# Phase C depthwise taps: paired channel-tile schedule, one work buffer per tile parity, and early centre taps moved from VectorE to ScalarE

A Trainium2 kernel in raw Bass, reviewed for correctness before it was run.

## The reference

~~~python
import numpy as np
import jax
import jax.numpy as jnp
def _softmax(x, axis=-1):
    return jax.nn.softmax(x, axis=axis)
def _gelu(x):
    return jax.nn.gelu(x, approximate=True)
def _silu(x):
    return jax.nn.silu(x)
def _sigmoid(x):
    return jax.nn.sigmoid(x)
def _layernorm(x, axis=-1, eps=1e-05):
    m = jnp.mean(x, axis=axis, keepdims=True)
    v = jnp.var(x, axis=axis, keepdims=True)
    return (x - m) / jnp.sqrt(v + eps)
def _scatter_add(tgt, idx, src, axis=0):
    return tgt.at[idx].add(src)
def _segment_sum(src, seg, n):
    return jax.ops.segment_sum(src, seg, n)
kernel_name = 'mk_conv_preact_d2_conv_nchw512_r2_31fa46'
def setup_inputs(seed: int=0):
    np.random.seed(seed)
    _w = jnp.asarray
    def _rec_inputs():
        import jax
        import jax.numpy as jnp
        _gk = jax.random.key(seed)
        x = -0.0003929 + 0.9999 * jax.random.normal(jax.random.fold_in(_gk, 1), (8, 256, 32, 32), jnp.float32)
        return x
    x = _rec_inputs()
    def _L0_conv_setup():
        import jax, jax.numpy as jnp
        import numpy as np
        from jax import lax
        K = 5
        WIN = (1, 1, K, K)
        PAD = ((0, 0), (0, 0), (K // 2, K // 2), (K // 2, K // 2))
        T_POOL = 0.9
        def _conv(x, w, b, pad, dil=(1, 1), groups=1):
            y = lax.conv_general_dilated(x, w, (1, 1), pad, rhs_dilation=dil, dimension_numbers=('NCHW', 'OIHW', 'NCHW'), feature_group_count=groups)
            return y + b[None, :, None, None]
        def _cbs(x, w, b):
            return jax.nn.silu(_conv(x, w, b, ((0, 0), (0, 0))))
        def _maxpool(x):
            return lax.reduce_window(x, -jnp.inf, lax.max, WIN, (1, 1, 1, 1), PAD)
        def _sumpool(x):
            return lax.reduce_window(x, 0.0, lax.add, WIN, (1, 1, 1, 1), PAD)
        def _tmaxavg(x):
            return T_POOL * _maxpool(x) + (1.0 - T_POOL) * (_sumpool(x) / (K * K))
        def _rwpool(x):
            c = lax.stop_gradient(jnp.max(x))
            e = jnp.exp(x - c)
            return _sumpool(e * x) / (_sumpool(e) + 1e-06)
        key = jax.random.key(seed)
        ks = jax.random.split(key, 16)
        B, C1, H, W = (8, 256, 32, 32)
        c_ = C1 // 2
        c4 = c_ * 4
        C2 = 256
        f32 = jnp.float32
        def w(k, shape):
            return jax.random.normal(k, shape, f32) * 0.02
        return {'x': jax.random.normal(ks[0], (B, C1, H, W), f32), 'w_sta': w(ks[1], (c_, C1, 1, 1)), 'b_sta': jnp.zeros((c_,), f32), 'w_cv1': w(ks[2], (C2, c4, 1, 1)), 'b_cv1': jnp.zeros((C2,), f32), 'w_cv2': w(ks[3], (C2, c4, 1, 1)), 'b_cv2': jnp.zeros((C2,), f32), 'w_cvend': w(ks[4], (C2, c4, 1, 1)), 'b_cvend': jnp.zeros((C2,), f32), 'w_dwh': w(ks[5], (c4, 1, 1, 3)), 'b_dwh': jnp.zeros((c4,), f32), 'w_dwv': w(ks[6], (c4, 1, 3, 1)), 'b_dwv': jnp.zeros((c4,), f32), 'w_ddwh': w(ks[7], (c4, 1, 1, 3)), 'b_ddwh': jnp.zeros((c4,), f32), 'w_ddwv': w(ks[8], (c4, 1, 3, 1)), 'b_ddwv': jnp.zeros((c4,), f32), 'w_c1': w(ks[9], (c4, c4, 1, 1)), 'b_c1': jnp.zeros((c4,), f32)}
    _L0_conv_all = _L0_conv_setup()
    _L0_conv_in = {k: v for k, v in _L0_conv_all.items() if k in ('w_sta', 'b_sta', 'w_cv1', 'b_cv1', 'w_cv2', 'b_cv2', 'w_cvend', 'b_cvend', 'w_dwh', 'b_dwh', 'w_dwv', 'b_dwv', 'w_ddwh', 'b_ddwh', 'w_ddwv', 'b_ddwv', 'w_c1', 'b_c1')}
    del _L0_conv_all
    def _L1_conv_setup():
        import jax, jax.numpy as jnp
        import numpy as np
        DIM = 256
        key = jax.random.key(seed)
        k1, k2, k3 = jax.random.split(key, 3)
        x = jax.random.normal(k1, (4, DIM, 32, 32), dtype=jnp.float32)
        w1 = jax.random.normal(k2, (DIM, DIM), dtype=jnp.float32) * DIM ** (-0.5)
        w2 = jax.random.normal(k3, (DIM, DIM), dtype=jnp.float32) * DIM ** (-0.5)
        return {'x': x, 'w1': w1, 'w2': w2}
    _L1_conv_all = _L1_conv_setup()
    _L1_conv_in = {k: v for k, v in _L1_conv_all.items() if k in ('w1', 'w2')}
    del _L1_conv_all
    return {'x': x, 'L0_conv_w_sta': _L0_conv_in['w_sta'], 'L0_conv_b_sta': _L0_conv_in['b_sta'], 'L0_conv_w_cv1': _L0_conv_in['w_cv1'], 'L0_conv_b_cv1': _L0_conv_in['b_cv1'], 'L0_conv_w_cv2': _L0_conv_in['w_cv2'], 'L0_conv_b_cv2': _L0_conv_in['b_cv2'], 'L0_conv_w_cvend': _L0_conv_in['w_cvend'], 'L0_conv_b_cvend': _L0_conv_in['b_cvend'], 'L0_conv_w_dwh': _L0_conv_in['w_dwh'], 'L0_conv_b_dwh': _L0_conv_in['b_dwh'], 'L0_conv_w_dwv': _L0_conv_in['w_dwv'], 'L0_conv_b_dwv': _L0_conv_in['b_dwv'], 'L0_conv_w_ddwh': _L0_conv_in['w_ddwh'], 'L0_conv_b_ddwh': _L0_conv_in['b_ddwh'], 'L0_conv_w_ddwv': _L0_conv_in['w_ddwv'], 'L0_conv_b_ddwv': _L0_conv_in['b_ddwv'], 'L0_conv_w_c1': _L0_conv_in['w_c1'], 'L0_conv_b_c1': _L0_conv_in['b_c1'], 'L1_conv_w1': _L1_conv_in['w1'], 'L1_conv_w2': _L1_conv_in['w2']}
def reference(x, L0_conv_w_sta, L0_conv_b_sta, L0_conv_w_cv1, L0_conv_b_cv1, L0_conv_w_cv2, L0_conv_b_cv2, L0_conv_w_cvend, L0_conv_b_cvend, L0_conv_w_dwh, L0_conv_b_dwh, L0_conv_w_dwv, L0_conv_b_dwv, L0_conv_w_ddwh, L0_conv_b_ddwh, L0_conv_w_ddwv, L0_conv_b_ddwv, L0_conv_w_c1, L0_conv_b_c1, L1_conv_w1, L1_conv_w2):
    import jax
    import jax.numpy as jnp
    def _L0_conv_ref(x, w_sta, b_sta, w_cv1, b_cv1, w_cv2, b_cv2, w_cvend, b_cvend, w_dwh, b_dwh, w_dwv, b_dwv, w_ddwh, b_ddwh, w_ddwv, b_ddwv, w_c1, b_c1):
        import jax, jax.numpy as jnp
        import numpy as np
        from jax import lax
        K = 5
        WIN = (1, 1, K, K)
        PAD = ((0, 0), (0, 0), (K // 2, K // 2), (K // 2, K // 2))
        T_POOL = 0.9
        def _conv(x, w, b, pad, dil=(1, 1), groups=1):
            y = lax.conv_general_dilated(x, w, (1, 1), pad, rhs_dilation=dil, dimension_numbers=('NCHW', 'OIHW', 'NCHW'), feature_group_count=groups)
            return y + b[None, :, None, None]
        def _cbs(x, w, b):
            return jax.nn.silu(_conv(x, w, b, ((0, 0), (0, 0))))
        def _maxpool(x):
            return lax.reduce_window(x, -jnp.inf, lax.max, WIN, (1, 1, 1, 1), PAD)
        def _sumpool(x):
            return lax.reduce_window(x, 0.0, lax.add, WIN, (1, 1, 1, 1), PAD)
        def _tmaxavg(x):
            return T_POOL * _maxpool(x) + (1.0 - T_POOL) * (_sumpool(x) / (K * K))
        def _rwpool(x):
            c = lax.stop_gradient(jnp.max(x))
            e = jnp.exp(x - c)
            return _sumpool(e * x) / (_sumpool(e) + 1e-06)
        x_aux = _cbs(x, w_sta, b_sta)
        y1 = [x_aux]
        y2 = [x_aux]
        for _ in range(3):
            y1.append(_tmaxavg(y1[-1]))
            y2.append(_rwpool(y2[-1]))
        y = jnp.concatenate([_cbs(jnp.concatenate(y1, 1), w_cv1, b_cv1), _cbs(jnp.concatenate(y2, 1), w_cv2, b_cv2)], 1)
        C = y.shape[1]
        a = _conv(y, w_dwh, b_dwh, ((0, 0), (1, 1)), groups=C)
        a = _conv(a, w_dwv, b_dwv, ((1, 1), (0, 0)), groups=C)
        a = _conv(a, w_ddwh, b_ddwh, ((0, 0), (2, 2)), dil=(1, 2), groups=C)
        a = _conv(a, w_ddwv, b_ddwv, ((2, 2), (0, 0)), dil=(2, 1), groups=C)
        a = _conv(a, w_c1, b_c1, ((0, 0), (0, 0)))
        return _cbs(y * a, w_cvend, b_cvend)
    def _L1_conv_ref(x, w1, w2):
        import jax, jax.numpy as jnp
        import numpy as np
        DIM = 256
        b, c, h, w = x.shape
        scale = c ** (-0.5)
        f = x.reshape(b, c, h * w).transpose(0, 2, 1)
        q = jnp.einsum('bnc,dc->bnd', f, w1)
        attn = jnp.einsum('bnd,bmd->bnm', q, f) * scale
        attn = jax.nn.softmax(attn, axis=-1)
        v = jnp.einsum('bnc,dc->bnd', f, w2)
        mixed = jnp.einsum('bnm,bmd->bnd', attn, v)
        return mixed.transpose(0, 2, 1).reshape(b, c, h, w)
    def _gn(v, G=32, eps=1e-05):
        B_, C_, H_, W_ = v.shape
        g = v.reshape(B_, G, C_ // G, H_, W_)
        m = jnp.mean(g, axis=(2, 3, 4), keepdims=True)
        s = jnp.var(g, axis=(2, 3, 4), keepdims=True)
        return ((g - m) / jnp.sqrt(s + eps)).reshape(v.shape)
    def _ln_c(v, eps=1e-06):
        m = jnp.mean(v, axis=1, keepdims=True)
        s = jnp.var(v, axis=1, keepdims=True)
        return (v - m) / jnp.sqrt(s + eps)
    def _ln_t(v, eps=1e-05):
        m = jnp.mean(v, axis=-1, keepdims=True)
        s = jnp.var(v, axis=-1, keepdims=True)
        return (v - m) / jnp.sqrt(s + eps)
    def _to_tokens(v):
        B_, C_, H_, W_ = v.shape
        return v.reshape(B_, C_, H_ * W_).transpose(0, 2, 1)
    def _from_tokens(t, like):
        B_, C_, H_, W_ = like.shape
        return t.transpose(0, 2, 1).reshape(B_, C_, H_, W_)
    x = x + _L0_conv_ref(_gn(x), L0_conv_w_sta, L0_conv_b_sta, L0_conv_w_cv1, L0_conv_b_cv1, L0_conv_w_cv2, L0_conv_b_cv2, L0_conv_w_cvend, L0_conv_b_cvend, L0_conv_w_dwh, L0_conv_b_dwh, L0_conv_w_dwv, L0_conv_b_dwv, L0_conv_w_ddwh, L0_conv_b_ddwh, L0_conv_w_ddwv, L0_conv_b_ddwv, L0_conv_w_c1, L0_conv_b_c1)
    x = x + _L1_conv_ref(_gn(x), L1_conv_w1, L1_conv_w2)
    return x
_drawn_inputs = setup_inputs
def setup_inputs(seed=0):
    import zlib
    import numpy as np
    out = dict(_drawn_inputs(seed))
    spreads = {'L0_conv_b_sta': (0.0, 0.8),
     'L0_conv_b_cv1': (0.0, 0.8),
     'L0_conv_b_cv2': (0.0, 0.8),
     'L0_conv_b_cvend': (0.0, 2.0),
     'L0_conv_b_dwh': (0.0, 2.0),
     'L0_conv_b_dwv': (0.0, 0.8),
     'L0_conv_b_ddwh': (0.0, 0.8),
     'L0_conv_b_ddwv': (0.0, 0.8),
     'L0_conv_b_c1': (0.0, 0.8)}
    factors = {'L0_conv_w_sta': 8.0,
     'L0_conv_w_cv1': 8.0,
     'L0_conv_w_cv2': 8.0,
     'L0_conv_w_cvend': 8.0,
     'L0_conv_w_dwh': 8.0,
     'L0_conv_w_dwv': 8.0,
     'L0_conv_w_ddwh': 8.0,
     'L0_conv_w_ddwv': 8.0,
     'L0_conv_w_c1': 8.0,
     'L1_conv_w1': 30.069,
     'L1_conv_w2': 5.953}
    for name, (base, spread) in spreads.items():
        noise = np.random.default_rng([zlib.crc32(name.encode()), seed]).standard_normal(out[name].shape)
        drawn = base * np.exp(spread * noise) if base else spread * noise
        out[name] = jnp.asarray(drawn.astype(out[name].dtype))
    for name, factor in factors.items():
        out[name] = (out[name] * factor).astype(out[name].dtype)
    return out
~~~

## The kernel before

This version passed the check below.

Parts that the change does not touch are left out, as marked.

~~~python
import concourse.bass as bass
from concourse import mybir
from contextlib import ExitStack
F32 = mybir.dt.float32
F32R = mybir.dt.float32r
ALU = mybir.AluOpType
ACT = mybir.ActivationFunctionType
AX = mybir.AxisListType.X
RMAX = bass.bass_isa.ReduceOp.max
P = 128
B = 8
C = 256
CT = C // P
H = W = 32
N = H * W
HALF = 512
C4 = 512
KT = C4 // P
LEVELS = 3
WP = W + 4
GROUP = C // 32
T_POOL = 0.9
K2 = 25
LOWEST = -3.4028235e38
STAGES = 4
COLUMNS = {"b_sta": 1, "b_cv1": CT, "b_cv2": CT, "b_cvend": CT, "b_c1": KT,
           "taps": STAGES * KT * 3, "b_taps": STAGES * KT}
SPLIT = {"w1": (CT, C), "w2": (CT, C), "cvend": (KT, C), "c1": (KT, C4), "cv2": (KT, C)}
EXP_LN, SILU = "natural_log_exp_and_others", "silu_and_others"
# ... lines 30 to 34 left out
class Steps:
    def __init__(self, eng, counted, image, k=0):
        self.eng, self.counted, self.image, self.k = eng, counted, image, k
    def did(self, ins):
        self.k += 1
        ins.then_inc(self.counted.sem, 1)
    def wait(self):
        self.eng.wait_ge(self.counted.sem, self.counted.at(self.image, self.k))
MIX = 7
def wait(eng, sig, image, k):
    eng.wait_ge(sig.sem, sig.at(image, k))
def image2d(ap):
    return ap.rearrange("p (h w) -> p h w", w=W)
class Chain:
    def __init__(self, ctx, nc):
        def sb(name, shape):
            return ctx.enter_context(nc.sbuf_tensor(name, shape, F32))
        def counted(name, per):
            return Signal(ctx.enter_context(nc.semaphore("chain_" + name)), per)
# ... lines 54 to 68 left out
        self.borders = ctx.enter_context(nc.semaphore("chain_borders"))
        self.gate = ctx.enter_context(nc.semaphore("chain_gate"))
# ... lines 71 to 100 left out
    def box_sums_end(self, pool, i, level):
# ... lines 102 to 104 left out
        self.add(own, self.sum_b[:, :, :], self.sum_b[:, :, :], self.tall_sum[:, 4:H + 4])
    def add(self, own, out, in0, in1, first=False):
        if not first:
            own.wait()
# ... lines 109 to 141 left out
class Pooled:
    ORDER = (0, 2, 1, 3)
    def __init__(self, ctx, nc, levels, chain):
        self.nc, self.chain = nc, chain
        self.second = ctx.enter_context(nc.sbuf_tensor("pooled", [P, N], F32))
        self.shared = ctx.enter_context(nc.sbuf_tensor("q_all", [P, KT, N], F32R))
        self.other = None
        self.second_in = Signal(ctx.enter_context(nc.semaphore("pooled_second_in")), 16)
        self.others_in = Signal(ctx.enter_context(nc.semaphore("pooled_others_in")), 16)
        self.stored = [ctx.enter_context(nc.semaphore(f"stored{u}")) for u in range(2)]
        self.hi_done = Signal(ctx.enter_context(nc.semaphore("pooled_hi")), KT)
        self.lo_done = Signal(ctx.enter_context(nc.semaphore("pooled_lo")), KT)
# ... lines 154 to 166 left out
    def split_hi(self, act, i, n):
        k = self.ORDER[n]
        if k:
            wait(act, self.second_in if k == 2 else self.others_in, i, 16)
        self.nc.scalar.copy(image2d(self.hi(k)), self.raw(k)).then_inc(self.hi_done.sem, 1)
    def split_lo(self, dve, i, n):
# ... lines 173 to 176 left out
def phase_a(nc, x, w, consts, keep, levels, rmc, box, chain, pooled):
    with ExitStack() as ctx:
        def sb(name, shape, dt=F32):
            return ctx.enter_context(nc.sbuf_tensor(name, shape, dt))
        def sem(name):
            return ctx.enter_context(nc.semaphore(name))
# ... lines 183 to 198 left out
        ps = ctx.enter_context(nc.psum_tensor("ps_a", [P, 2, N], F32))
        ps_mean = ctx.enter_context(nc.psum_tensor("ps_mean", [P, HALF], F32))
        ps_var = ctx.enter_context(nc.psum_tensor("ps_var", [P, HALF], F32))
# ... lines 202 to 245 left out
        def _(act):
            loads = [(keep["group"][:, :], consts["group"]), (w_sta[:, :, :], rows("sta")),
                     (keep["columns"][:, :], w["columns"]), (keep["ident"][:, :], consts["ident"])]
            for dst, src in loads:
                act.dma_start(dst, src).then_inc(sta_in, 16)
            nc.scalar.preload_act_table_set(SILU)
            act.wait_ge(sta_in, 16 * len(loads))
# ... lines 253 to 316 left out
        def _(dve):
# ... lines 318 to 323 left out
            def deviations(g):
# ... lines 325 to 332 left out
                dve.wait_ge(dev_done, 3 * g + 1)
                nc.vector.tensor_tensor(dev[:, part], dev[:, part], dev[:, part], ALU.mult).then_inc(dev_done, 1)
                dve.wait_ge(dev_done, 3 * g + 2)
                nc.vector.tensor_tensor(spread[:, part], dev[:, part], mv[:, part, 1], ALU.add).then_inc(dev_done, 1)
                dve.wait_ge(var_done, g + 1)
                nc.vector.tensor_scalar(spread[:, part], ps_var[:, part], 1e-5, None, ALU.add).then_inc(eps_done, 1)
            def shifts(g):
                part = of_group(g)
                dve.wait_ge(rstd_done, g + 2)
                nc.vector.scalar_tensor_tensor(shift[:, part], ps_mean[:, part], -1.0, rstd[:, part], ALU.mult, ALU.mult).then_inc(shift_done, 1)
                dve.wait_ge(shift_done, g + 1)
            def normalise(n):
                u = n % 2
                dve.wait_ge(sta_done, n + 1)
                for t in range(CT):
                    at = n * CT + t
                    nc.vector.tensor_scalar(xn[:, u, t], x_all[:, n, t], rstd[:, at:at + 1], shift[:, at:at + 1],
                                            ALU.mult, ALU.add).then_inc(xn_done, 1)
            def maximum(n):
                dve.wait_ge(stem_done, n + 3)
# ... lines 353 to 377 left out
def phase_b(nc, keep, levels, rmc, box, chain, pooled):
    with ExitStack() as ctx:
        def sb(name, shape, dt=F32):
            return ctx.enter_context(nc.sbuf_tensor(name, shape, dt))
        def sem(name):
            return ctx.enter_context(nc.semaphore("b_" + name))
# ... lines 384 to 397 left out
        ps_t = ctx.enter_context(nc.psum_tensor("ps_t", [P, 2, N], F32))
        ps_e = ctx.enter_context(nc.psum_tensor("ps_e", [P, N], F32))
        ps_ey = ctx.enter_context(nc.psum_tensor("ps_ey", [P, N], F32))
# ... lines 401 to 410 left out
        block = ctx.enter_context(nc.Block())
        def images(eng, head, step, tail, unroll_final=False):
            def level_of(level, final):
                def one(h, u, m=None):
# ... lines 415 to 419 left out
                else:
                    one(0, 0, 0)
                    with eng.Fori(0, B // 2 - 2) as h:
                        one(h, 1)
                        one(h + 1, 0)
                    for m in range(B - 3, B):
                        one(m // 2, m % 2, m)
                tail(level, level * (B // 2) + B // 2, final)
            with eng.Fori(0, LEVELS - 1) as level:
                level_of(level, False)
            level_of(LEVELS - 1, True)
        @block.sync
        def _(sp):
# ... lines 433 to 446 left out
            def step(level, q, h, u, m, behind, ahead, final):
                if m is None or m < (B - 4 if final else B - 2):
                    load(q + 2, u)
                if final and m == 3:
                    sp.wait_ge(stored[0], 16 * ((B // 2) * LEVELS + 1))
                    pooled.load_others(sp, 0)
# ... lines 453 to 458 left out
        def _(pe):
# ... lines 460 to 466 left out
            def box_sum(out, hi, lo, lo_ready):
                rows, bank = P // W, HALF // W
                started = set()
                for part in (hi, lo):
                    if part is lo:
                        pe.wait_ge(*lo_ready)
                    for k in range(N // P):
                        first, end = max(rows * k - 2, 0), min(rows * k + rows + 2, H)
                        for b in range(first // bank, (end - 1) // bank + 1):
                            r0, r1 = max(first, b * bank), min(end, (b + 1) * bank)
                            c0 = (r0 - (rows * k - 2)) * W
                            last = nc.tensor.matmul(out[:, r0 * W:r1 * W], part[:, k * P:(k + 1) * P],
                                                    box[:, c0:c0 + (r1 - r0) * W], start=(b not in started),
                                                    stop=(part is lo and k == N // P - 1), skip_group_check=True)
                            started.add(b)
                return last
            def sum_e(q, u):
# ... lines 484 to 505 left out
        def _(act):
# ... lines 507 to 530 left out
            def step(level, q, h, u, m, behind, ahead, final):
# ... lines 532 to 536 left out
                if m == B - 3:
                    chain.average(act, 0, level)
                if m == B - 2 and not final:
                    chain.pad_next(act, 0, level + 1)
            nc.scalar.preload_act_table_set(EXP_LN)
# ... lines 542 to 544 left out
        def _(pool):
# ... lines 546 to 558 left out
            def step(level, q, h, u, m, behind, ahead, final):
# ... lines 560 to 563 left out
                if m == 0:
                    chain.box_sums_end(pool, 0, level)
                if m == B - 2 and not final:
                    chain.box_sums_start(pool, 0, level + 1)
            pool.sem_inc(ey_lo_done, 2)
# ... lines 569 to 571 left out
        def _(dve):
            def product(q, u):
                n = q * 2 + u
                dve.wait_ge(exp_done, n + 1)
                dve.wait_ge(ey_lo_done, n + 1)
                nc.vector.tensor_tensor(ey[:, u], ps_t[:, u], e[:, u], ALU.mult).then_inc(ey_done, 1)
            def residual(q, u):
                n = q * 2 + u
                dve.wait_ge(r_done, n * 2 + 2)
                dve.wait_ge(y_done, n + 1)
                nc.vector.scalar_tensor_tensor(newton[:, u], ps_e[:, :], 1e-6, r[:, u], ALU.add, ALU.mult).then_inc(newton_done, 1)
            def improve(q, u):
                n = q * 2 + u
                dve.wait_ge(newton_done, n * 2 + 3)
                nc.vector.scalar_tensor_tensor(newton[:, u], newton[:, u], 2.0, r[:, u], ALU.subtract, ALU.mult).then_inc(newton_done, 1)
            def divide(q, u):
                n = q * 2 + u
                dve.wait_ge(newton_done, n * 2 + 4)
                dve.wait_ge(sum_ey_done, n + 3)
                dve.wait_ge(stored[u], q * 16 + 16 * (B // 2))
                nc.vector.scalar_tensor_tensor(y_out[:, u], newton[:, u], -1.0, ps_ey[:, :], ALU.mult, ALU.mult).then_inc(y_done, 1)
            def maximum(q, h, u):
                dve.wait_ge(y_done, q * 2 + u + 3)
# ... lines 595 to 600 left out
            def step(level, q, h, u, m, behind, ahead, final):
# ... lines 602 to 607 left out
                if m == 0:
                    chain.column_maxima(dve, 0, level)
                if behind and not final:
                    maximum(q - 1 + u, h - 1 + u, 1 - u)
                if m == B - 3:
                    chain.mixture(dve, 0, level)
            def tail(level, q, final):
                divide(q - 1, 1)
                if not final:
                    maximum(q - 1, B // 2 - 1, 1)
            dve.sem_inc(ey_done, 2)
# ... lines 619 to 622 left out
def kept_tensors(ctx, nc):
    shapes = {"ident": [P, P], "group": [P, P], "cv1": [P, KT, C],
              "columns": [P, sum(COLUMNS.values())], "minus_half": [P, B * CT]}
    keep = {k: ctx.enter_context(nc.sbuf_tensor("k_" + k, v, F32)) for k, v in shapes.items()}
    at = 0
    for k, n in COLUMNS.items():
        keep[k] = keep["columns"][:, at:at + n]
        at += n
    keep["taps"] = keep["taps"].rearrange("p (s t k) -> p s t k", s=STAGES, t=KT)
    keep["b_taps"] = keep["b_taps"].rearrange("p (s t) -> p s t", s=STAGES)
    for k, (tiles, cols) in SPLIT.items():
        for part in ("_hi", "_lo"):
            keep[k + part] = ctx.enter_context(nc.sbuf_tensor("k_" + k + part, [P, tiles, cols], F32R))
# ... lines 636 to 652 left out
BEFORE, TILES = 7, N // P
ORDER = (2, 3, 0, 1)
def phase_c(nc, x, out, keep, levels, chain, pooled):
    with ExitStack() as ctx:
        def sb(name, shape, dt=F32):
            return ctx.enter_context(nc.sbuf_tensor(name, shape, dt))
        def signal(name, per, credit=0):
            return Signal(ctx.enter_context(nc.semaphore("c_" + name)), per, credit)
        y = sb("y", [P, KT, N])
        a = sb("a", [P, KT, N])
        x1 = sb("x1", [P, CT, N])
        f_all = sb("f_all", [P, KT, N], F32R)
        q_all = pooled.shared
# ... lines 666 to 685 left out
        slots = [ctx.enter_context(nc.psum_tensor(f"slot{n}", [P, N], F32)) for n in range(3)]
        ps_o = ctx.enter_context(nc.psum_tensor("ps_o", [P, HALF], F32))
        ps_ot = ctx.enter_context(nc.psum_tensor("ps_ot", [P, HALF], F32))
# ... lines 689 to 691 left out
        y_ready = signal("y_ready", KT)
        taps_centre = signal("taps_centre", KT * STAGES)
        taps = signal("taps", 2 * KT * STAGES)
        a_hi_done = signal("a_hi", KT)
        a_lo_done = signal("a_lo", KT)
# ... lines 697 to 725 left out
        stats_gate = ctx.enter_context(nc.semaphore("c_gate"))
        block = ctx.enter_context(nc.Block())
        x_v = x.rearrange("b (t p) h w -> b p t (h w)", p=P)
        out_v = out.rearrange("b (t p) h w -> b p t (h w)", p=P)
        def steps(eng, step):
            step(0, True, False, True)
            with eng.Fori(1, B - 1) as i:
                step(i, True, True, True)
            step(B - 1, True, True, False)
            step(B, False, True, False)
        def slot_uses(conv, attn):
            uses = [("cv", k) for k in range(2 * CT)] if conv else []
            if attn:
                uses += [("qv", k) for k in range(4)] + [("s", 0)]
                for t in range(TILES):
                    uses += [("s", t + 1)] * (t + 1 < TILES) + [("t", t)]
            return uses + ([("c1", k) for k in range(KT)] + [("ce", k) for k in range(CT)] if conv else [])
        def slot_plan(conv, attn):
            first = 1 if attn else 0
            return {use: slots[(first + n) % 3] for n, use in enumerate(slot_uses(conv, attn))}
        def schedule(attn):
            if attn:
                return [(c, s) for c in range(KT) for s in range(STAGES)]
            return [(0, 0), (0, 1), (1, 0), (0, 2), (1, 1), (0, 3), (1, 2), (2, 0),
                    (1, 3), (2, 1), (3, 0), (2, 2), (3, 1), (2, 3), (3, 2), (3, 3)]
        def stage(n, attn):
            c, s = schedule(attn)[n]
            if attn or c % 2 == 0:
                w0, w1 = chain.work_a[:, 0:N], chain.work_b[:, :]
            else:
                w0, w1 = x1[:, 0], x1[:, 1]
            c = ORDER[c]
            src, dst = ((y[:, c], w0), (w0, w1), (w1, w0), (w0, a[:, c]))[s]
            return c, s, src, dst
        def finished(c, s, attn):
            return 2 * schedule(attn).index((c, s)) + 2
        def wait_before(eng, i, n, attn):
            c, s = schedule(attn)[n]
            if s:
                wait(eng, taps, i, finished(c, s - 1, attn))
            else:
                wait(eng, y_ready, i, c + 1)
                if c > (0 if attn else 1):
                    wait(eng, taps, i, finished(c - (1 if attn else 2), STAGES - 1, attn))
        @block.sync
        def _(sp):
            def load_chain(i):
                sp.dma_start(chain.stem[:, :], levels[i]).then_inc(chain.loaded.sem, 16)
            def step(i, conv, attn, chained):
                if chained:
                    wait(sp, chain.padded, i, 2)
                    if attn:
                        wait(sp, turned, i - 2, TILES)
                    load_chain(i + 1)
                    wait(sp, pooled.lo_done, i, 2)
                    pooled.load_second(sp, i + 1)
                if attn:
                    wait(sp, result, i - 1, TILES)
                    sp.dma_start(out_v[i - 1], x1[:, :, :]).then_inc(stored.sem, 16)
                    wait(sp, stored, i - 1, 16)
                if conv and not attn:
                    wait(sp, taps, i, 2 * KT * STAGES)
                if conv:
                    sp.dma_start(x1[:, :, :], x_v[i]).then_inc(x_loaded.sem, 16)
                if chained:
                    wait(sp, c1, i, KT)
                    pooled.load_others(sp, i + 1)
            for u in range(2):
                sp.wait_ge(pooled.stored[u], 16 * (B // 2) * (LEVELS + 1))
            steps(sp, step)
        @block.gpsimd
        def _(pool):
            def inputs_lo(i, n):
                k = ORDER[n]
                wait(pool, a_hi_done, i, n + 1)
                nc.gpsimd.tensor_tensor(a_lo[:, k], a[:, k], a_hi[:, k].bitcast(F32), ALU.subtract).then_inc(a_lo_done.sem, 1)
            def box_sums(i, level):
                chain.box_sums_start(pool, i, level)
                chain.box_sums_end(pool, i, level)
            def step(i, conv, attn, chained):
                if attn:
                    wait(pool, norm, i - 1, 4)
                    nc.gpsimd.tensor_tensor(rstd[:, :], spread[:, :], keep["minus_half"][:, 0:CT], ALU.pow).then_inc(rstd_done.sem, 1)
                if attn and conv:
                    for t in range(CT):
                        wait(pool, f_hi_done, i - 1, t + 1)
                        nc.gpsimd.tensor_tensor(f_lo[:, t], a[:, t], f_hi[:, t].bitcast(F32), ALU.subtract).then_inc(f_lo_done.sem, 1)
                if chained:
                    wait(pool, chain.done, i, MIX * LEVELS)
                if chained and attn:
                    box_sums(i + 1, 0)
                if conv:
                    for n in range(KT):
                        inputs_lo(i, n)
                        if not attn and n == 0:
                            chain.box_sums_start(pool, i + 1, 0)
                        if not attn and n == 1:
                            chain.box_sums_end(pool, i + 1, 0)
                if chained:
# ... lines 825 to 828 left out
        def _(pe):
            def released(use, i, own):
                kind, k = use
                image = i if own else i - 1
                return {"cv": (y_ready, image, k + 1), "c1": (gated, image, k + 1), "ce": (ended, image, k + 1),
                        "qv": (qv_lo, i - 1, k + 1), "s": (prob_done, i - 1, k + 1), "t": (pt_lo_done, i - 1, k + 1)}[kind]
            def step(i, conv, attn, chained):
                uses, slots_of = slot_uses(conv, attn), slot_plan(conv, attn)
                def claim(kind, k):
# ... lines 838 to 842 left out
                    return slots_of[kind, k]
                def cv1(m, between=None):
                    slot = claim("cv", CT + m)
                    for h in range(2):
                        for k in range(KT):
                            if m == 0 and h == 0 and k:
                                wait(pe, chain.done, i, MIX * k)
                            rows = chain.wide[:, k, h * (H // 2):(h + 1) * (H // 2), 2:2 + W]
                            last = nc.tensor.matmul(slot[:, h * HALF:(h + 1) * HALF], keep["cv1"][:, k, cols(m)], rows,
                                                    start=(k == 0), stop=(k == KT - 1))
                        if h == 0 and between:
                            between()
                    last.then_inc(cv.sem, 1)
                def cols(m):
# ... lines 857 to 878 left out
                def c1_alone():
                    ms = range(KT - 1)
                    slot = [claim("c1", m) for m in ms]
                    for n, k in enumerate(ORDER):
                        for part, (name, inputs, done) in enumerate((("c1_hi", a_hi, a_hi_done), ("c1_lo", a_hi, a_hi_done),
                                                                     ("c1_hi", a_lo, a_lo_done))):
                            wait(pe, done, i, n + 1)
                            for m in ms:
                                for h in range(2):
                                    hs = slice(h * HALF, (h + 1) * HALF)
                                    last = nc.tensor.matmul(slot[m][:, hs], keep[name][:, k, cols(m)], inputs[:, k, hs],
                                                            start=(n == 0 and part == 0), stop=(n == KT - 1 and part == 2))
                                if n == KT - 1 and part == 2:
                                    last.then_inc(c1.sem, 1)
                def split_product(out, pairs, lo_ready=None):
                    parts = [(lh, rh) for lh, ll, rh, rl in pairs] + [(ll, rh) for lh, ll, rh, rl in pairs] \
                        + [(lh, rl) for lh, ll, rh, rl in pairs]
                    for n, (lhs, rhs) in enumerate(parts):
                        if n == 2 * len(pairs) and lo_ready:
                            lo_ready()
                        last = nc.tensor.matmul(out, lhs, rhs, start=(n == 0), stop=(n == len(parts) - 1))
# ... lines 900 to 936 left out
                if conv:
                    cv2(0)
                    cv2(1)
                    wait(pe, chain.padded, i, 1)
                    cv1(0, between=means if attn else None)
                elif attn:
                    means()
# ... lines 944 to 947 left out
                if attn:
# ... lines 949 to 965 left out
                    for t in range(TILES):
                        if t + 1 < TILES:
                            score(t + 1)
                        if t > 1:
                            turn_back(t - 2)
                        if t and t + 1 < TILES:
                            mix(t - 1)
                        turn(t)
# ... lines 974 to 977 left out
                if conv:
                    if not attn:
                        c1_alone()
                    for m in range(0 if attn else KT - 1, KT):
                        product_split("c1", m, "c1", tiles_of(a_hi), tiles_of(a_lo), c1, ORDER, when(a_hi_done), when(a_lo_done))
                    for m in range(CT):
                        product_split("ce", m, "cvend", tiles_of(y_hi), tiles_of(y_lo), cvend, range(KT), when(y_hi_done), when(y_lo_done))
            pe.sem_inc(turned.sem, TILES)
            steps(pe, step)
        @block.scalar
        def _(act):
            def step(i, conv, attn, chained):
                def silu_cv(k):
                    c = ORDER[k]
                    wait(act, cv, i, k + 1)
                    bias = keep["b_cv1"][:, c:c + 1] if c < CT else keep["b_cv2"][:, c - CT:c - CT + 1]
                    nc.scalar.activation(y[:, c], slots_of["cv", k][:, :], ACT.Silu, bias=bias).then_inc(y_ready.sem, 1)
                def centre_tap(n):
                    c, s, src, dst = stage(n, attn)
                    wait_before(act, i, n, attn)
                    if attn and n == 2 * STAGES + 3:
                        wait(act, f_lo_done, i - 1, CT)
                    nc.scalar.activation(dst, src, ACT.Identity, scale=keep["taps"][:, s, c, 1:2],
                                         bias=keep["b_taps"][:, s, c:c + 1]).then_inc(taps_centre.sem, 1)
                def exponent(t):
                    wait(act, maxed, i - 1, t + 1)
                    if t:
                        wait(act, turned, i - 1, t)
                    elif chained:
                        wait(act, chain.padded, i + 1, 2)
                    nc.scalar.activation(prob[:, :], slots_of["s", t][:, :], ACT.Exp, bias=minus_max[:, t:t + 1],
                                         accum_out=row_sum[:, t:t + 1]).then_inc(prob_done.sem, 1)
                def turned_hi(t):
                    wait(act, turned, i - 1, t + 1)
                    nc.scalar.copy(pt_hi[:, t % 2], slots_of["t", t][:, :]).then_inc(pt_hi_done.sem, 1)
                def inputs_hi(n):
                    wait(act, taps, i, finished(n, STAGES - 1, attn))
                    nc.scalar.copy(a_hi[:, ORDER[n]], a[:, ORDER[n]]).then_inc(a_hi_done.sem, 1)
                def gated_hi(m):
                    wait(act, gated, i, m + 1)
                    nc.scalar.copy(y_hi[:, m], y[:, m]).then_inc(y_hi_done.sem, 1)
                def scale_mixed(t):
                    wait(act, pv, i - 1, t + 1)
                    wait(act, inverse, i - 1, t + 1)
                    nc.scalar.activation(mixed[:, t % 2], ps_o[:, 0:C], ACT.Copy, scale=row_inv[:, t:t + 1]).then_inc(mixed_done.sem, 1)
                slots_of = slot_plan(conv, attn)
                if conv and not attn:
                    for n, (c, s) in enumerate(schedule(attn)):
                        if s == 0:
                            silu_cv(c)
                        centre_tap(n)
                        if (c, s) == (KT - 1, 0):
                            chain.pad_first(act, i + 1)
                        if s == STAGES - 1 and c:
                            inputs_hi(c - 1)
                elif conv:
                    silu_cv(0)
                    silu_cv(1)
                if attn:
                    for t in range(CT):
                        wait(act, norm, i - 1, 6)
                        nc.scalar.activation(a[:, t], x1[:, t], ACT.Identity, scale=rstd[:, t:t + 1],
                                             bias=shift[:, t:t + 1]).then_inc(f_done.sem, 1)
                        wait(act, f_done, i - 1, t + 1)
                        nc.scalar.copy(f_hi[:, t], a[:, t]).then_inc(f_hi_done.sem, 1)
                if conv and attn:
                    silu_cv(2)
                    silu_cv(3)
                if attn:
                    for k in range(4):
                        wait(act, qv, i - 1, k + 1)
                        src = slots_of["qv", k][:, :]
                        if k < 2:
                            nc.scalar.activation(q_hi[:, k], src, ACT.Copy, scale=C ** -0.5).then_inc(qv_hi.sem, 1)
                        else:
                            nc.scalar.copy(v_all[:, k - 2], src).then_inc(qv_hi.sem, 1)
                if chained and attn:
                    wait(act, cv, i, 2 * CT)
                    chain.pad_first(act, i + 1)
                if attn:
                    if conv:
                        centre_tap(BEFORE)
                    for t in range(TILES):
                        if t > 1:
                            scale_mixed(t - 2)
                        if t:
                            turned_hi(t - 1)
                        exponent(t)
                        if t == TILES - 1:
                            turned_hi(t)
                        if conv and BEFORE + t + 1 < KT * STAGES:
                            centre_tap(BEFORE + t + 1)
                    if conv:
                        inputs_hi(0)
# ... lines 1072 to 1093 left out
                if conv:
                    for m in range(CT):
                        wait(act, cvend, i, m + 1)
                        nc.scalar.activation(a[:, m], slots_of["ce", m][:, :], ACT.Silu, bias=keep["b_cvend"][:, m:m + 1]).then_inc(ended.sem, 1)
                        if chained and m == 0:
                            pooled.split_hi(act, i + 1, 2)
                            pooled.split_hi(act, i + 1, 3)
                if chained:
                    chain.average(act, i + 1, LEVELS - 1)
            for n in range(KT):
                pooled.split_hi(act, 0, n)
            steps(act, step)
        @block.vector
        def _(dve):
            def step(i, conv, attn, chained):
                def outer_taps(n):
                    c, s, src, dst = stage(n, attn)
                    if attn and n < BEFORE:
                        wait_before(dve, i, n, attn)
                        nc.vector.tensor_scalar(dst, src, keep["taps"][:, s, c, 1:2], keep["b_taps"][:, s, c:c + 1],
                                                ALU.mult, ALU.add).then_inc(taps_centre.sem, 1)
                    wait(dve, taps_centre, i, n + 1)
                    src, dst = image2d(src), image2d(dst)
                    d = 1 if s < 2 else 2
                    for k, tap in ((0, 0), (1, 2)):
                        if tap == 0:
                            far, near = slice(d, W), slice(0, W - d)
                        else:
                            far, near = slice(0, W - d), slice(d, W)
                        o, u = (dst[:, :, far], src[:, :, near]) if s % 2 == 0 else (dst[:, far], src[:, near])
                        if k:
                            wait(dve, taps, i, 2 * n + 1)
                        nc.vector.scalar_tensor_tensor(o, u, keep["taps"][:, s, c, tap:tap + 1], o, ALU.mult, ALU.add).then_inc(taps.sem, 1)
                def turned_lo(t):
                    wait(dve, pt_hi_done, i - 1, t + 1)
                    nc.vector.tensor_tensor(pt_lo[:, t % 2], slots_of["t", t][:, :], pt_hi[:, t % 2].bitcast(F32),
# ... lines 1130 to 1136 left out
                def add_attention(t):
                    wait(dve, back, i - 1, t + 1)
                    part = x1[:, :, t * P:(t + 1) * P]
                    nc.vector.tensor_tensor(part, ps_ot[:, 0:C].rearrange("p (d n) -> p d n", d=CT), part, ALU.add).then_inc(result.sem, 1)
                def gate(m):
                    wait(dve, c1, i, m + 1)
                    nc.vector.scalar_tensor_tensor(y[:, m], slots_of["c1", m][:, :], keep["b_c1"][:, m:m + 1], y[:, m],
                                                   ALU.add, ALU.mult).then_inc(gated.sem, 1)
                def gated_lo(m):
                    wait(dve, y_hi_done, i, m + 1)
                    nc.vector.tensor_tensor(y_lo[:, m], y[:, m], y_hi[:, m].bitcast(F32), ALU.subtract).then_inc(y_lo_done.sem, 1)
                def add_l0(m):
                    wait(dve, x_loaded, i, 16)
                    wait(dve, ended, i, m + 1)
                    nc.vector.tensor_tensor(x1[:, m], a[:, m], x1[:, m], ALU.add).then_inc(added.sem, 1)
                    wait(dve, added, i, m + 1)
                    for h in range(2):
                        nc.vector.bn_stats(stats[:, m, h, :], x1[:, m, h * HALF:(h + 1) * HALF]).then_inc(bn.sem, 1)
                slots_of = slot_plan(conv, attn)
                before = iter(range(BEFORE if attn else KT * STAGES))
                if attn:
                    small = Steps(dve, norm, i - 1)
                    wait(dve, group_mean, i - 1, 1)
                    small.did(nc.vector.tensor_tensor(dev[:, :], mv[:, :, 0], ps_o[:, 0:CT], ALU.subtract))
                    small.wait()
                    small.did(nc.vector.tensor_tensor(dev[:, :], dev[:, :], dev[:, :], ALU.mult))
                    small.wait()
                    small.did(nc.vector.tensor_tensor(spread[:, :], dev[:, :], mv[:, :, 1], ALU.add))
                if conv:
                    outer_taps(next(before))
                if attn:
                    wait(dve, group_var, i - 1, 1)
                    small.did(nc.vector.tensor_scalar(spread[:, :], ps_ot[:, 0:CT], 1e-5, None, ALU.add))
                    small.did(nc.vector.tensor_scalar(gmean[:, :], ps_o[:, 0:CT], -1.0, None, ALU.mult))
                    small.wait()
                    wait(dve, rstd_done, i - 1, 1)
                    small.did(nc.vector.tensor_tensor(shift[:, :], gmean[:, :], rstd[:, :], ALU.mult))
                if conv:
                    outer_taps(next(before))
                if not conv:
                    for t in range(CT):
                        wait(dve, f_hi_done, i - 1, t + 1)
                        nc.vector.tensor_tensor(f_lo[:, t], a[:, t], f_hi[:, t].bitcast(F32), ALU.subtract).then_inc(f_lo_done.sem, 1)
                if conv:
                    for n in before:
                        outer_taps(n)
                        if attn and n == BEFORE - 2:
                            break
                if attn:
                    for k in range(4):
                        if conv and k == 2:
                            outer_taps(next(before))
                        wait(dve, qv_hi, i - 1, k + 1)
                        src = slots_of["qv", k][:, :]
                        if k < 2:
                            nc.vector.scalar_tensor_tensor(q_lo[:, k], src, C ** -0.5, q_hi[:, k].bitcast(F32),
                                                           ALU.mult, ALU.subtract).then_inc(qv_lo.sem, 1)
                        else:
                            nc.vector.tensor_tensor(v_all[:, CT + k - 2], src, v_all[:, k - 2].bitcast(F32),
                                                    ALU.subtract).then_inc(qv_lo.sem, 1)
                    maximum(0)
                    for t in range(TILES):
                        if t:
                            turned_lo(t - 1)
                        if conv:
                            outer_taps(BEFORE + t)
                        if t + 1 < TILES:
                            maximum(t + 1)
                        invert(t)
                        if t > 1:
                            add_attention(t - 2)
                    turned_lo(TILES - 1)
                    for n in range(BEFORE + TILES, KT * STAGES if conv else 0):
                        outer_taps(n)
                if chained:
                    wait(dve, taps, i, 2 * KT * STAGES)
                    chain.row_maxima(dve, i + 1, 0)
                if attn:
# ... lines 1215 to 1259 left out
def program(nc, x, w, consts, levels, out):
    with ExitStack() as ctx:
# ... lines 1262 to 1264 left out
        with ExitStack() as stem_and_levels:
            box = stem_and_levels.enter_context(nc.sbuf_tensor("box", [P, 8 * W], F32R))
            rmc = stem_and_levels.enter_context(nc.sbuf_tensor("rmc", [P, B], F32))
# ... lines 1268 to 1270 left out
def kernel(**inputs):
# ... lines 1272 to 1276 left out
    for k in ("sta", "cv1", "cv2", "cvend", "c1"):
        arrays["w_" + k] = np.ascontiguousarray(inputs["L0_conv_w_" + k][:, :, 0, 0].T)
    for k in ("w1", "w2"):
        arrays["w_" + k] = np.ascontiguousarray(inputs["L1_conv_" + k].T)
    for k, v in constants().items():
        arrays["const_" + k] = v
    aps = {k: nc.dram_tensor("in_" + k, v.shape, F32, kind="ExternalInput").ap() for k, v in arrays.items()}
    levels = nc.dram_tensor("levels", ((LEVELS + 1) * B, P, N), F32, kind="Internal").ap()
    out = nc.dram_tensor("out", (B, C, H, W), F32, kind="ExternalOutput").ap()
# ... lines 1286 to 1292 left out
~~~

## The change

In attention steps, the four depthwise stages of phase C now process channel tiles in interleaved pairs, so each centre tap there depends on work two places back and ScalarE and VectorE can overlap. Even tiles ping-pong between `chain.work_a` and their slice of `a`, and odd tiles between `chain.work_b` and theirs. This frees `x1` from scratch duty and drops a wait before its load. ScalarE takes over the first seven centre taps that VectorE used to compute in attention steps, placed among the SiLU and normalisation work.

~~~diff
--- before.py
+++ after.py
@@ -744,19 +744,16 @@
             first = 1 if attn else 0
             return {use: slots[(first + n) % 3] for n, use in enumerate(slot_uses(conv, attn))}
         def schedule(attn):
             if attn:
-                return [(c, s) for c in range(KT) for s in range(STAGES)]
+                return [(c + u, s) for c in range(0, KT, 2) for s in range(STAGES) for u in range(2)]
             return [(0, 0), (0, 1), (1, 0), (0, 2), (1, 1), (0, 3), (1, 2), (2, 0),
                     (1, 3), (2, 1), (3, 0), (2, 2), (3, 1), (2, 3), (3, 2), (3, 3)]
         def stage(n, attn):
             c, s = schedule(attn)[n]
-            if attn or c % 2 == 0:
-                w0, w1 = chain.work_a[:, 0:N], chain.work_b[:, :]
-            else:
-                w0, w1 = x1[:, 0], x1[:, 1]
+            between = chain.work_b[:, :] if c % 2 else chain.work_a[:, 0:N]
             c = ORDER[c]
-            src, dst = ((y[:, c], w0), (w0, w1), (w1, w0), (w0, a[:, c]))[s]
+            src, dst = ((y[:, c], between), (between, a[:, c]), (a[:, c], between), (between, a[:, c]))[s]
             return c, s, src, dst
         def finished(c, s, attn):
             return 2 * schedule(attn).index((c, s)) + 2
         def wait_before(eng, i, n, attn):
@@ -764,10 +761,10 @@
             if s:
                 wait(eng, taps, i, finished(c, s - 1, attn))
             else:
                 wait(eng, y_ready, i, c + 1)
-                if c > (0 if attn else 1):
-                    wait(eng, taps, i, finished(c - (1 if attn else 2), STAGES - 1, attn))
+                if c > 1:
+                    wait(eng, taps, i, finished(c - 2, STAGES - 1, attn))
         @block.sync
         def _(sp):
             def load_chain(i):
                 sp.dma_start(chain.stem[:, :], levels[i]).then_inc(chain.loaded.sem, 16)
@@ -782,10 +779,8 @@
                 if attn:
                     wait(sp, result, i - 1, TILES)
                     sp.dma_start(out_v[i - 1], x1[:, :, :]).then_inc(stored.sem, 16)
                     wait(sp, stored, i - 1, 16)
-                if conv and not attn:
-                    wait(sp, taps, i, 2 * KT * STAGES)
                 if conv:
                     sp.dma_start(x1[:, :, :], x_v[i]).then_inc(x_loaded.sem, 16)
                 if chained:
                     wait(sp, c1, i, KT)
@@ -994,9 +989,9 @@
                     nc.scalar.activation(y[:, c], slots_of["cv", k][:, :], ACT.Silu, bias=bias).then_inc(y_ready.sem, 1)
                 def centre_tap(n):
                     c, s, src, dst = stage(n, attn)
                     wait_before(act, i, n, attn)
-                    if attn and n == 2 * STAGES + 3:
+                    if attn and schedule(attn)[n] == (2, 1):
                         wait(act, f_lo_done, i - 1, CT)
                     nc.scalar.activation(dst, src, ACT.Identity, scale=keep["taps"][:, s, c, 1:2],
                                          bias=keep["b_taps"][:, s, c:c + 1]).then_inc(taps_centre.sem, 1)
                 def exponent(t):
@@ -1030,28 +1025,36 @@
                             chain.pad_first(act, i + 1)
                         if s == STAGES - 1 and c:
                             inputs_hi(c - 1)
                 elif conv:
-                    silu_cv(0)
-                    silu_cv(1)
+                    for n in range(CT):
+                        silu_cv(n)
+                    for n in range(3):
+                        centre_tap(n)
                 if attn:
                     for t in range(CT):
                         wait(act, norm, i - 1, 6)
                         nc.scalar.activation(a[:, t], x1[:, t], ACT.Identity, scale=rstd[:, t:t + 1],
                                              bias=shift[:, t:t + 1]).then_inc(f_done.sem, 1)
                         wait(act, f_done, i - 1, t + 1)
                         nc.scalar.copy(f_hi[:, t], a[:, t]).then_inc(f_hi_done.sem, 1)
+                        if conv:
+                            centre_tap(3 + t)
                 if conv and attn:
                     silu_cv(2)
+                    centre_tap(5)
                     silu_cv(3)
+                    centre_tap(6)
                 if attn:
                     for k in range(4):
                         wait(act, qv, i - 1, k + 1)
                         src = slots_of["qv", k][:, :]
                         if k < 2:
                             nc.scalar.activation(q_hi[:, k], src, ACT.Copy, scale=C ** -0.5).then_inc(qv_hi.sem, 1)
                         else:
                             nc.scalar.copy(v_all[:, k - 2], src).then_inc(qv_hi.sem, 1)
+                        if conv and k == 1 and BEFORE == 8:
+                            centre_tap(7)
                 if chained and attn:
                     wait(act, cv, i, 2 * CT)
                     chain.pad_first(act, i + 1)
                 if attn:
@@ -1107,12 +1110,8 @@
         def _(dve):
             def step(i, conv, attn, chained):
                 def outer_taps(n):
                     c, s, src, dst = stage(n, attn)
-                    if attn and n < BEFORE:
-                        wait_before(dve, i, n, attn)
-                        nc.vector.tensor_scalar(dst, src, keep["taps"][:, s, c, 1:2], keep["b_taps"][:, s, c:c + 1],
-                                                ALU.mult, ALU.add).then_inc(taps_centre.sem, 1)
                     wait(dve, taps_centre, i, n + 1)
                     src, dst = image2d(src), image2d(dst)
                     d = 1 if s < 2 else 2
                     for k, tap in ((0, 0), (1, 2)):
@@ -1179,9 +1178,9 @@
                         nc.vector.tensor_tensor(f_lo[:, t], a[:, t], f_hi[:, t].bitcast(F32), ALU.subtract).then_inc(f_lo_done.sem, 1)
                 if conv:
                     for n in before:
                         outer_taps(n)
-                        if attn and n == BEFORE - 2:
+                        if attn and n == 5:
                             break
                 if attn:
                     for k in range(4):
                         if conv and k == 2:
@@ -1194,8 +1193,10 @@
                         else:
                             nc.vector.tensor_tensor(v_all[:, CT + k - 2], src, v_all[:, k - 2].bitcast(F32),
                                                     ALU.subtract).then_inc(qv_lo.sem, 1)
                     maximum(0)
+                    if conv and BEFORE == 8:
+                        outer_taps(7)
                     for t in range(TILES):
                         if t:
                             turned_lo(t - 1)
                         if conv:
~~~

## The check

The check is the build for the chip, then a run in the instruction-level simulator with its race detector on. The run must end, and the outputs must be finite and agree with the reference within bounds. The ways it can end:

A. it passes
B. a data race: two accesses to the same memory (SBUF, PSUM or DRAM) that nothing orders, a PSUM bank conflict among them
C. a semaphore race: a wait that different increments can meet, or an increment or clear that is not ordered with a wait and can change what the wait sees
D. deadlock or hang: instructions wait on each other for ever, whether the build finds the cycle, the simulator stops, or the run times out
E. NaN or inf turns up in an output or on the way
F. wrong values: finite, but they differ from the reference by more than the check allows
G. a read of memory that was never written or still holds another tile's data, or an access out of bounds
H. the build refuses the kernel: no space, an operand or instruction that the hardware rules do not allow, or a check of the builder such as low-precision accumulation
I. the chip stops the program with an error

## The review, before the run

**Schedule and counts.** With `attn`, n=0..15 is (0,0),(1,0),(0,1),(1,1),…,(3,3).
- ScalarE issues taps 0–2, then 3 and 4 in the `t` loop, 5 and 6 around `silu_cv(2)` and `silu_cv(3)`, 7 as `centre_tap(BEFORE)`, and 8–15 in the tile loop. That is sixteen increments of `taps_centre`, all from one engine.
- VectorE runs `outer_taps` 0, 1, 2–5, then 6 at `k == 2`, 7–14 in the tile loop and 15 afterwards. That gives 32 increments of `taps`.
- `BEFORE` is 7, so both `BEFORE == 8` branches are dead.

**Deadlock.**
- Tap 2 waits for `taps` 2 (`outer_taps(0)`). That needs `group_mean`, which PE makes inside `cv1(0)` with no further ScalarE work.
- Tap 3 waits for 4 (`outer_taps(1)`, after norm step 6). Taps 4, 5 and 6 wait for 6, 8 and 10, all issued by VectorE before its q/v loop.
- `outer_taps(6)` needs tap 6, which precedes ScalarE's q/v work.
- In the tile loop each tap now depends on n-2 or earlier, which is looser than before. No cycle found.

**Buffers within one image.**
- Stage 2 overwrites `between` only after `finished(c, 1)`, and stage 3 overwrites `a[:, c]` after `finished(c, 2)`.
- Tiles 2 and 3 reuse `work_a` and `work_b` after `finished(c - 2, STAGES - 1)`. The unpaired order of image 0 obeys the same waits.

**`a`.**
- `a[:, 0]` and `a[:, 1]` hold normalised features. Their first tap write is (2,1), n=10, and it waits for `f_lo_done` CT. Tap 11 follows on the same engine.
- `a[:, 2]` and `a[:, 3]` are now written at n=2 and n=3. GpSimd's old reads are closed by PE's `a_lo_done` waits before `cv`.

**`x1`.** It is no longer scratch, so dropping the SP wait in step 0 is sound. Later loads still follow `stored`.

**Shapes and numerics.** Slices are N wide. Scale and bias on ScalarE match the old multiply-add up to rounding.

**Least trusted: first use of `work_a` and `work_b` in steps i ≥ 1.**
- These buffers belong to the pooling chain. VectorE's maxima use them, as `wait(dve, taps, i, 2 * KT * STAGES)` before `chain.row_maxima` shows. The final maximum presumably stays in one of them until `chain.mixture` reads it.
- Previously VectorE wrote taps 0 and 1 itself, after its own chain work in program order. Now ScalarE writes them, and the first tile of each parity has only `wait(eng, y_ready, i, c + 1)`.
- `y_ready` 1 and 2 come from ScalarE's own `silu_cv(0)` and `silu_cv(1)`, which wait for `cv` 1 and 2.
- Those are PE's `cv2(0)` and `cv2(1)`. They run before `wait(pe, chain.padded, i, 1)` and before `wait(pe, chain.done, i, MIX * k)` in `cv1(0)`. The wait for 21 that proves the level-2 mixture complete is therefore behind the increments ScalarE observes.
- The claims add only `gated` 4 and `ended` 1 of the previous image.
- ScalarE's last chain act, `chain.average(act, i + 1, LEVELS - 1)`, feeds the mixture rather than following it.
- The engines run in parallel unless a semaphore joins them (the Trainium skill, "The Big Picture").

**What could rescue it.** `cv2` presumably needs all `lo_done` counts. If VectorE ran its last `split_lo` after the level-2 mixture, the order would hold. That tail is not shown. ScalarE's order (`split_hi` 2 and 3 after the first `ended`, average last) suggests VectorE mirrors it, with the splits first and the mixture at the end. Tap 1 on `work_b`, or tap 0 on `work_a`, would then be unordered against VectorE. Real timing probably hides this, but a race detector would not.

A 36%, B 51%, C 2%, D 4%, E 1%, F 3%, G 1%, H 2%, I 0%

Forecast: B

## The result

The version failed with a data race.

~~~text
RaceCondition: Single-core race (core 0)
WRITE(work_a) without proper synchronization with prior op READ(work_a) which is DVE instruction #296, but this WRITE is only synchronized with DVE instructions through #291.
Prior Instruction I-5907 : DVE TensorTensor wait:S[chain_done]>=39 out=[dt.float32@work_b_set:[[1024, 128], [1, 1024]]] in=[dt.float32@work_a_set:[[1088, 128], [1, 1024]], dt.float32@work_a_set+64:[[1088, 128], [1, 1024]]] op=AluOpType.max  update:S[chain_done]++1
Current Instruction I-5252 : ACT Activation wait:S[c_y_ready]>=R[Activation_tmp_5243] out=[dt.float32@work_a_set:[[1088, 128], [1, 1024]]] in=[dt.float32@y_set+2048:[[4096, 128], [1, 1024]], dt.float32@k_columns_set+61:[[75, 128], [1, 1]], dt.float32@k_columns_set+18:[[75, 128], [1, 1]], 0] func=ActivationFunctionType.Identity  update:S[c_taps_centre]++1
~~~

## The repair

A later version passed the same check. Against the failing version:

~~~diff
--- before.py
+++ after.py
@@ -758,18 +758,20 @@
             return 2 * schedule(attn).index((c, s)) + 2
         def wait_before(eng, i, n, attn):
             c, s = schedule(attn)[n]
             if s:
                 wait(eng, taps, i, finished(c, s - 1, attn))
             else:
                 wait(eng, y_ready, i, c + 1)
                 if c > 1:
                     wait(eng, taps, i, finished(c - 2, STAGES - 1, attn))
+                else:
+                    wait(eng, chain.done, i, MIX * LEVELS)
         @block.sync
         def _(sp):
             def load_chain(i):
                 sp.dma_start(chain.stem[:, :], levels[i]).then_inc(chain.loaded.sem, 16)
             def step(i, conv, attn, chained):
                 if chained:
                     wait(sp, chain.padded, i, 2)
                     if attn:
                         wait(sp, turned, i - 2, TILES)
~~~

## Why

**The access named.** The ScalarE write reads `y_set+2048`, which is `y[:, 2]`. Its bias column is `k_columns_set+61` and its scale column `+18`. From `COLUMNS`, `taps` starts at column 11 and `b_taps` at 59, so these are stage 0 and channel tile 2. `ORDER[0]` is 2, so this is `centre_tap(0)`, which writes `between` = `chain.work_a[:, 0:N]`. Its wait is register-valued (`S[c_y_ready]>=R`), which fits the `Fori(1, B - 1)` loop.

The prior VectorE op is a maximum over `work_a` and `work_a+64`, two rows of 32 apart, written to `work_b`. It waits for `chain_done>=39`. PE's waits of `MIX * k` for k up to 3 suggest 21 increments per image. Then 39 = 21 + 18: image 1, third level, the fifth of its seven counted steps. The value is constant, so the op fits step 0, which works on the chain of image `i + 1`. The write that meets it would then be in trip i = 1. `Signal` itself is left out, so this count is an inference.

**Why nothing orders the two.** In the earlier version, VectorE computed the first `BEFORE` centre taps of attention steps itself (`if attn and n < BEFORE:`). Its own program order placed them after its chain work and after its own waits on `chain.done`. The change deleted those lines and gave the taps to ScalarE.

For tile 0, `wait_before` leaves only `wait(eng, y_ready, i, c + 1)`. `y_ready` 1 comes from ScalarE's `silu_cv(0)`, which waits for `cv` 1, which PE raises in `cv2(0)`. The PE waits on `chain.done` that are printed are in `cv1`, after both `cv2` calls. ScalarE therefore inherits VectorE's progress only as far as whatever `cv2` and earlier waits require. The tool puts that at #291, while the read is #296.

Tile 1 has the same gap on `work_b`, which the reported op writes. `y_ready` 2 comes from `cv2(1)`, also ahead of `cv1`. The message names one race, so this second one was not shown.

**The repair.** It adds an `else` to `wait_before`: `wait(eng, chain.done, i, MIX * LEVELS)`. For tiles 0 and 1 of each image, ScalarE now waits until all 21 chain steps of that image are counted, which is 42 for i = 1. The reported maximum raises `chain_done` itself, so the wait covers its completion. This is a real ordering and does not merely silence the check.

Tiles 2 and 3 need no extra wait. They wait for the last tap of the tile two places earlier, which follows the guarded one. The next chain use of the buffers by VectorE already sits behind `wait(dve, taps, i, 2 * KT * STAGES)`. The repaired version passed, so the new wait closes no cycle.

**Not involved.** The repair leaves these as they were:
- the paired order in `schedule`
- the removal of `x1` as scratch and of the SP wait
- the `(2, 1)` condition on `f_lo_done`
- the `BEFORE == 8` branches, which are dead at `BEFORE = 7`

**Not settled.** Which instruction #291 is, and through which semaphore ScalarE learned of it, is not shown. Nor is it shown whether the two accesses overlapped in simulated time or were only unordered.

## On a chip

It could do harm: if ScalarE overwrites `work_a` before VectorE has finished the maximum, the pooled values of that image can be wrong, and nothing in the printed code would report it. This rests on the code, the tool message and the Trainium skill, "The Big Picture", which says that engines run in parallel and that unsynchronised access to the same memory is a real hazard; whether chip timing would make the two meet is not shown.

## The review in hindsight

The review was right in letter and place. The deciding step was to ask what the moved taps had relied on: "Previously VectorE wrote taps 0 and 1 itself, after its own chain work in program order." It then followed `y_ready` back through `cv` to PE and saw that the `cv2` calls precede the printed PE waits on `chain.done` for that image.

It expected `chain.mixture` to read the final maximum from one of the buffers; the tool named a maximum that reads `work_a` and writes `work_b`, which does not contradict that. One detail was weaker: "Real timing probably hides this" had no support in any line or run.

The open question it marked, where VectorE's last `split_lo` stands relative to the chain's end, lay in lines left out. The tool answered only that the order reached #291 and fell short of #296.

## What to carry to other kernels

When an instruction moves from one engine to another, list every buffer it reads or writes and find which earlier and later accesses were ordered only by the old engine's own waits or program order; check each again, and those on another engine than the new one now need an order through semaphores. Trace the waits that remain back through every engine, and note where the needed wait sits: one that another engine executes after the increment being relied on proves nothing. Check the first use of a shared scratch buffer in each trip separately, because waits between its later uses do not cover it.
